# A change to a kernel

A Trainium2 kernel in raw Bass. Each change is traced through the code before it is run; then its result is given, and at the end why.

## The inputs

The reference program's inputs, by name, type and shape:

~~~text
L0_attn_x: float32 [4, 1024, 128]
L0_attn_Wq: float32 [128, 512]
L0_attn_Wkv: float32 [128, 1024]
L0_attn_Wout: float32 [512, 128]
L0_attn_lambda_q1: float32 [32]
L0_attn_lambda_k1: float32 [32]
L0_attn_lambda_q2: float32 [32]
L0_attn_lambda_k2: float32 [32]
L0_attn_gamma: float32 [64]
L0_ffn_sim_matrix: float32 [128, 16]
L0_ffn_gates: float32 [16]
L0_ffn_q_proj: float32 [16, 128, 64]
L0_ffn_k_proj: float32 [16, 128, 64]
L0_ffn_v_proj: float32 [16, 128, 64]
L0_ffn_o_proj: float32 [16, 64, 128]
~~~

## The kernel

This version passes the check below. Parts that the changes do not touch are left out, as marked.

~~~python
import math
from contextlib import ExitStack
import numpy as np
import concourse.bass as bass
from concourse import mybir
F32 = mybir.dt.float32
F16 = mybir.dt.float16
BF16 = mybir.dt.bfloat16
U32 = mybir.dt.uint32
ALU = mybir.AluOpType
ACT = mybir.ActivationFunctionType
AX = mybir.AxisListType
P = 128
B, T, C = 4, 1024, 128
NT = T // P
H, D = 8, 32
DV = 2 * D
G = H // 2
STEPS = B * G
UNITS = 16
ITERS = STEPS // 2
SLOTS = 2 * UNITS
HALF = T // 2
LAMBDA_INIT = 0.8 - 0.6 * math.exp(-0.3)
QSCALE = D ** -0.5
RMS_EPS = 1e-8
LN_EPS = 1e-5
TRANS_LAG = 3
SCALE_V = 768
DVE_COPIES = ()
RMS_AFTER = 4
PV_LAG = 11
PV_END = PV_LAG + NT - 1
COPY_LAG = PV_END
ROWS_LAG = COPY_LAG + 1
STAT_LAG = ROWS_LAG + 1
NORM_LAG = STAT_LAG + 3
COLS_LAG = NORM_LAG + 1
PROJECT_LAG = COLS_LAG + 1
TAIL_SLOTS = PROJECT_LAG + 3
PROJ_SLOTS = {4: ("v1", 0), 5: ("k0", 1), 7: ("k1", 1), 12: ("v0", 1), 13: ("q0", 2), 15: ("q1", 2)}
PARTS = ("q0", "q1", "k0", "k1", "v0", "v1")
AHEAD = ("q0", "q1", "k0", "k1", "v0")
FIRST_SLOTS = {1: ("q0", 1), 3: ("q1", 1), 2: ("ln", 0), 6: ("ln", 1), 8: ("ln", 2), 9: ("ln", 3), 10: ("ln", 4), 11: ("ln", 5)}
E, DE = 16, 64
MASKED = -1e30
GATE_LEAST = 1e-12
PART2_LAG = 3
POOL_BATCHES, DVE_BATCHES = (0, 1), (2, 3)
LN_ORDER = (2, 0, 3, 1)
RSQ_SHIFT = 2.0 ** 30
RSQ_LEAST = 2.0 ** -64
def unit_of(s):
    j, u = divmod(s, UNITS)
    return j, j % 2, u // 8, (u // 4) % 2, u % 4, u % 8
def present(half, first, last):
    return not (first and half < 0) and not (last and half > 3)
def half_at(s, lag, first, last):
    half, rest = divmod(s - lag, 8)
    return half if rest == 0 and present(half, first, last) else None
def misc_fill(s, first, last):
    if first and s in FIRST_SLOTS:
        return FIRST_SLOTS[s]
    for stage, lag in (("rows", ROWS_LAG), ("cols", COLS_LAG), ("project", PROJECT_LAG)):
        if (s - lag) % 8 == 0:
            half = half_at(s, lag, first, last)
            return None if half is None else (stage, half)
    if s % UNITS not in PROJ_SLOTS or (first and s < 0):
        return None
    part, ahead = PROJ_SLOTS[s % UNITS]
    step = s // UNITS + ahead
    return None if last and step > 1 else (part, step)
def misc_fill_before(s, first, last):
    for r in range(s - 1, s - UNITS - 1, -1):
        if first and r < 0:
            return (AHEAD[-1], 0)
        if found := misc_fill(r, first, last):
            return found
def block_kernel(nc, x, wq, wkv, wout, lq1, lk1, lq2, lk2, gamma, sim, gates, eq, ek, ev, eo, out):
    ctx = ExitStack()
    with ctx:
        stack_of = {"memory": ctx}
        def sb(name, shape, dt=F32):
            return stack_of["memory"].enter_context(nc.sbuf_tensor(name, shape, dt))
        def ps(name, shape, dt=F32):
            return stack_of["memory"].enter_context(nc.psum_tensor(name, shape, dt))
        def sem(name):
            return ctx.enter_context(nc.semaphore(name))
        resid = sb("resid", [P, B * NT, C])
        xnT = sb("xnT", [P, B * T])
        wo_sb = sb("wo_sb", [P, G, C])
        gcol = sb("gcol", [P, 1])
        ident = sb("ident", [P, P])
        lam_in = sb("lam_in", [P, 4, D])
        lam_pr = sb("lam_pr", [P, 2, D])
        lam = sb("lam", [P, 6])
        stat = sb("stat", [P, 8, B * NT])
        simn = sb("simn", [P, E])
# ... lines 99 to 102 left out
        identb = sb("identb", [P, P], BF16)
        identh = sb("identh", [P, P], F16)
        causal = sb("causal", [P, P], BF16)
        part1 = ExitStack()
        stack_of["memory"] = part1
        xg = sb("xg", [P, 2, T])
        wg = sb("wg", [P, 2, 3, P])
        split = sb("split", [P, 4, T], F16)
        qa = sb("qa", [P, 2, 4, T], F16)
        ka = sb("ka", [P, 2, 4, T], F16)
        v_sb = sb("v_sb", [P, 2, NT, P])
        prob1 = sb("prob1", [P, 4, T])
        prob2 = sb("prob2", [P, 2, T])
        probT = sb("probT", [P, 2, NT, 2, HALF])
        negmax = sb("negmax", [P, 2, 2])
        sums = sb("sums", [P, 4, 2, 8])
        recip2 = sb("recip2", [P, 2])
        ccol = sb("ccol", [P, 2])
        attnT = sb("attnT", [P, HALF])
        attn = sb("attn", [P, 4, 2, DV])
        rms_const = sb("rms_const", [P, 2])
        attn_sq = sb("attn_sq", [P, 4, 2, DV])
        attn_n = sb("attn_n", [P, 4, 2, DV])
        attn_nT = sb("attn_nT", [P, 4, P])
        tl = sb("tl", [P, 12, 8])
        xn_last = sb("xn_last", [P, T])
        xc_all = probT[:, 0, :, :, :].rearrange("p a b c -> p (a b c)")[:, 0:B * T]
        xn_all = probT[:, 1, :, :, :].rearrange("p a b c -> p (a b c)")[:, 0:B * T]
        xc, xn, xsq = ([f(b) for b in range(B)] for f in (
            lambda b: xc_all[:, b * T:(b + 1) * T], lambda b: xn_all[:, b * T:(b + 1) * T] if b < B - 1 else xn_last[:, :], lambda b: prob1[:, b, :]))
        score_ps = ps("score_ps", [P, 2, T])
        trans_ps = ps("trans_ps", [P, 2, 512])
        attn_ps = ps("attn_ps", [P, HALF])
        misc_ps = ps("misc_ps", [P, 512])
        ahead_ps = [score_ps[:, n // 2, n % 2 * HALF:(n % 2 + 1) * HALF] for n in range(4)] + [misc_ps[:, :]]
        part1.close()
        stack_of["memory"] = ctx
        ew = sb("ew", [P, E, 3 * DE])
        eow = sb("eow", [P, E // 2, C])
        x2n = xnT.rearrange("p (t c) -> p t c", c=C)
        x2c = sb("x2c", [P, B * NT, C])
        x2sq = sb("x2sq", [P, 2, T])
# ... lines 145 to 170 left out
        y_ps = ps("y_ps", [P, 512])
        x_in, const_in = [sem(f"x_in{b}") for b in range(B)], sem("const_in")
        ident_ok, lam_ok, wo_ok, lam_chain, lam_exp = (sem(n) for n in ("ident_ok", "lam_ok", "wo_ok", "lam_chain", "lam_exp"))
        ln_v, ln_sq, ln_y, ln_T, ln_A, ln_V, ln_late = (sem(n) for n in ("ln_v", "ln_sq", "ln_y", "ln_T", "ln_A", "ln_V", "ln_late"))
        ln_mean_v, ln_mean, ln_centred, ln_scale, ln_normed = (sem(n) for n in ("ln_mean_v", "ln_mean", "ln_centred", "ln_scale", "ln_normed"))
# ... lines 176 to 180 left out
        low_ok = {"q": sem("q_low_ok"), "k": sem("k_low_ok")}
        v_ok, scaled_P, scaled_V = sem("v_ok"), sem("scaled_P"), sem("scaled_V")
        score_ok, max_ok, exp_ok, rec_ok, c_ok, mix_ok = (sem(n) for n in ("score_ok", "max_ok", "exp_ok", "rec_ok", "c_ok", "mix_ok"))
        trans_ok, pv_ok, attnT_ok = (sem(n) for n in ("trans_ok", "pv_ok", "attnT_ok"))
        probT_ok = (sem("probT_ok_0"), sem("probT_ok_1"))
# ... lines 186 to 200 left out
        LNV = 18
        C2V = 10
        GNORM, GEXP = 8, 20
        def gate_ps(n, half):
            return (t_ps[:, half, :], s2_ps[:, half * 512:(half + 1) * 512])[n % 2]
        def misc_free(eng, s, it, first, last):
            kind, which = misc_fill_before(s, first, last)
            if kind in PARTS:
                read(eng, kind, 2 * it + which)
            elif kind == "ln":
                eng.wait_ge(ln_late, which + 1)
            elif kind == "rows":
                eng.wait_ge(attn_copied, 2 * (4 * it + which + 1))
            elif kind == "cols":
                eng.wait_ge(attn_nT_ok, 4 * it + which + 1)
            else:
                eng.wait_ge(resid_ok, 4 * it + which + 1)
        def read(eng, part, j):
            eng.wait_ge(v_ok if part[0] == "v" else low_ok[part[0]], 2 * j + int(part[1]) + 1)
        def copied_by_dve(s):
            return s % 8 in DVE_COPIES
        def copy_probT(eng, copy, it, s, n, bank, first, last):
            v = s - TRANS_LAG
            if (first and v < 0) or (last and v >= SLOTS):
                return
            half, u = v // 8, v % 8
            if u == 0 and not (first and half < 2):
                eng.wait_ge(pv_ok, 8 * (4 * it + half - 1))
            eng.wait_ge(trans_ok, 2 * (n - TRANS_LAG) + bank + 1)
            copy(probT[:, half % 2, 4 * bank:4 * bank + 4, u // 4, (u % 4) * P:(u % 4 + 1) * P],
                 trans_ps[:, bank, :].rearrange("p (k q) -> p k q", k=4)).then_inc(probT_ok[bank], 1)
        block = ctx.enter_context(nc.Block())
        @block.sync
        def _(sp):
            def weights(par, column0, done):
                for n, w in enumerate((wq[:, bass.ds(column0, P)], wkv[:, bass.ds(column0, P)],
                                       wkv[:, bass.ds(column0 + H * DV, P)])):
                    sp.dma_start(wg[:, par, n, :], w).then_inc(done, 16)
# ... lines 239 to 244 left out
            for n, v in enumerate((lq1, lk1, lq2, lk2)):
                sp.dma_start(lam_in[:, n, :], v.rearrange("(a d) -> a d", a=1).to_broadcast([P, D])).then_inc(const_in, 16)
            sp.dma_start(gcol[0:DV, :], gamma.rearrange("(d a) -> d a", a=1)).then_inc(const_in, 16)
            sp.dma_start(gcol[DV:P, :], gamma.rearrange("(d a) -> d a", a=1)).then_inc(const_in, 16)
            sp.dma_start(wo_sb[:, :, :], wout.rearrange("(g p) c -> p g c", p=P)).then_inc(const_in, 16)
            sp.dma_start(simn[:, :], sim).then_inc(const2_in, 16)
            sp.dma_start(sgate[:, :], gates.rearrange("(a e) -> a e", a=1).to_broadcast([P, E])).then_inc(const2_in, 16)
            out_rows = out.rearrange("b (t p) c -> p (b t) c", p=P)
            def load_step(par, token0, column0):
                weights(par, column0, step_in[par])
                sp.dma_start(xg[:, par, :], xnT[:, bass.ds(token0, T)]).then_inc(step_in[par], 16)
            def stack_rows(kind, par, subs, done):
                dst, base, order = {"q": (qa, 0, (0, 0, 1, 1)), "k": (ka, 2, (0, 1, 0, 1))}[kind]
                for sub in subs:
                    for row, part in enumerate(order):
                        sp.dma_start(dst[D * row:D * row + D, par, sub, :],
                                     split[D * sub:D * sub + D, base + part, :]).then_inc(done, 16)
            def stack(kind, par, j, scored=None):
                halves, tiles = 2 * (j + 1), None if scored is None else 2 * scored
                sp.wait_ge(low_ok[kind], halves)
                if scored is not None:
                    sp.wait_ge(score_ok, tiles)
                stack_rows(kind, par, range(4), stacked[kind])
# ... lines 268 to 275 left out
            def two_steps(it, first, last):
                for k in range(2):
                    j = 2 * it + k
                    if not last:
                        token0, column0 = (j + 2) // G * T, (j + 2) % G * P
                        sp.wait_ge(filled["v1"], j + 1)
                        load_step(k, token0, column0)
                    if not (last and k == 1):
                        stack("k", (k + 1) % 2, j + 1, None if first and k == 0 else UNITS * j)
                    if not last:
                        stack("q", k, j + 2, UNITS * (j + 1))
# ... lines 287 to 297 left out
            def store(tile, r):
                sp.wait_ge(y_done, tile + 1)
                sp.dma_start(out_rows[:, bass.ds(tile, 1), :], yo[:, r:r + 1, :]).then_inc(stored[r], 16)
# ... lines 301 to 306 left out
        def _(pool):
# ... lines 308 to 327 left out
            def tokens(ap):
                return ap.unsqueeze(2).to_broadcast([P, NT, C])
            def tiles(ap):
                return ap.rearrange("p (t c) -> p t c", t=NT)
            pool.wait_ge(ln_mean, 1)
            for b in range(1, B):
                pool.tensor_tensor(tiles(xc[b]), resid[:, b * NT:(b + 1) * NT, :],
                                   tokens(stat[:, 1, b * NT:(b + 1) * NT]), ALU.add).then_inc(ln_centred, 1)
            pool.wait_ge(ln_centred, B - 1)
            pool.wait_ge(ln_scale, 1)
            for b in range(1, B):
                pool.tensor_tensor(tiles(xn[b]), tiles(xc[b]), tokens(stat[:, 7, b * NT:(b + 1) * NT]),
                                   ALU.mult).then_inc(ln_normed, 1)
            def mix(n, u):
                pool.wait_ge(c_ok, n + 1)
                pool.tensor_tensor(prob2[:, u % 2, SCALE_V:T], prob2[:, u % 2, SCALE_V:T],
                                   ccol[:, u % 2:u % 2 + 1].to_broadcast([P, T - SCALE_V]), ALU.mult).then_inc(scaled_P, 1)
                pool.wait_ge(scaled_P, n + 1)
                pool.wait_ge(scaled_V, n + 1)
                pool.tensor_tensor(prob1[:, u, :], prob1[:, u, :], prob2[:, u % 2, :], ALU.add).then_inc(mix_ok, 1)
            def rms(h):
                pool.wait_ge(stat_ok, 2 * (h + 1))
                pool.tensor_tensor(tl[:, 2, :], tl[:, 1, :], tl[:, 1, :], ALU.mult).then_inc(rms_v, 1)
                pool.wait_ge(rms_v, 4 * h + 1)
                pool.tensor_tensor(tl[:, 3, :], tl[:, 2, :], tl[:, 0, :], ALU.mult).then_inc(rms_v, 1)
                pool.wait_ge(rms_v, 4 * h + 2)
                pool.tensor_tensor(tl[:, 4, :], tl[:, 3, :], rms_const[:, 0:1].to_broadcast([P, 8]), ALU.pow).then_inc(rms_v, 1)
                pool.wait_ge(rms_v, 4 * h + 3)
                pool.tensor_tensor(tl[:, 5, :], tl[:, 4, :], rms_const[:, 1:2].to_broadcast([P, 8]), ALU.add).then_inc(rms_v, 1)
            def units(h, tail):
                for u in range(8):
                    mix(8 * h + u, u % 4)
                    if tail and u == RMS_AFTER:
                        rms(h - 2)
# ... lines 362 to 369 left out
            for b in POOL_BATCHES:
                pool.tensor_tensor(x2c[:, b * NT:(b + 1) * NT, :], resid[:, b * NT:(b + 1) * NT, :],
                                   tokens(gs[:, 1, b * NT:(b + 1) * NT]), ALU.add).then_inc(g_cP, 1)
            pool.wait_ge(g_cP, 2)
            pool.wait_ge(g_scale, 1)
# ... lines 375 to 380 left out
            def scale_by_experts(m, r, peeled):
                if not peeled:
                    pool.wait_ge(xT_ps, 4 * (m - 1))
                pool.tensor_tensor(xs[:, r, :, :], x2n[:, bass.ds(m, 1), :].to_broadcast([P, E, C]),
                                   rw_all[:, bass.ds(m, 1), :].rearrange("p a e -> p e a").to_broadcast([P, E, C]),
                                   ALU.mult).then_inc(xs_ok, 1)
            scale_by_experts(0, 0, True)
# ... lines 388 to 392 left out
        def _(pe):
# ... lines 394 to 399 left out
            def proj_fill(part, into, x, par):
                half = int(part[1])
                if part[0] != "v":
                    mm = pe.matmul(into, wg[:, par, "qk".index(part[0]), :],
                                   x[:, half * HALF:(half + 1) * HALF], start=True, stop=True)
                else:
                    for t in range(4):
                        tile = half * 4 + t
                        mm = pe.matmul(into[:, t * P:(t + 1) * P], x[:, tile * P:(tile + 1) * P],
                                       wg[:, par, 2, :], start=True, stop=True)
                mm.then_inc(filled[part], 1)
# ... lines 411 to 413 left out
            for n, part in enumerate(AHEAD):
                proj_fill(part, ahead_ps[n], xnT[:, 0:T], 0)
            def scores(n, s, sub, peeled):
                j, par, half, head, qt, _ = unit_of(s)
                if not (peeled and n < 1):
                    pe.wait_ge(exp_ok, 2 * n - 1 + sub)
                q0 = (half * 4 + qt) * P
                for kh in range(2):
                    mm = pe.matmul(score_ps[:, sub, kh * HALF:(kh + 1) * HALF],
                                   qa[:, par, head * 2 + sub, q0:q0 + P],
                                   ka[:, par, head * 2 + sub, kh * HALF:(kh + 1) * HALF], start=True, stop=True)
                mm.then_inc(score_ok, 1)
            def slots(it, first, last):
# ... lines 427 to 430 left out
                for s in range(end):
# ... lines 432 to 435 left out
                    if not (first and u < 0) and not (last and u >= SLOTS):
                        pe.wait_ge(mix_ok, n - TRANS_LAG + 1)
                        for kb in range(2):
                            if not (first and u == 0):
# ... lines 440 to 445 left out
                    def values(head):
                        return pe.matmul(attn_ps[head * DV:(head + 1) * DV, :],
                                         v_sb[:, (half // 2) % 2, kt, head * DV:(head + 1) * DV],
                                         probT[:, half % 2, kt, head, :], start=kt == 0, stop=kt == 7)
# ... lines 450 to 467 left out
                    if fill:
# ... lines 469 to 491 left out
                        else:
                            pe.wait_ge(attn_nT_ok, 4 * it + which + 1)
                            if which == 0 and first:
                                pe.wait_ge(wo_ok, 1)
                            step = 2 * it + which // 2
                            wo_g = wo_sb[:, bass.ds(step % G, 1), :].rearrange("p a c -> p (a c)")
# ... lines 498 to 510 left out
            def gate_logits(n):
                b = LN_ORDER[n]
                pe.wait_ge(g_A, n + 1)
                pe.wait_ge(g_V, n + 1)
                if n == 0:
                    pe.wait_ge(c2_v, C2V)
                for t in range(NT):
                    mm = pe.matmul(qkv_ps[:, (b * NT + t) * E:(b * NT + t + 1) * E], x2T[:, n % 2, t * P:(t + 1) * P],
                                   simn[:, :], start=True, stop=True)
                mm.then_inc(g_lg, 1)
# ... lines 521 to 537 left out
            def tiles2(it, first, last):
                for t in range(NT + PART2_LAG if last else NT):
                    m = NT * it + t
                    def live(lag):
                        return not (first and t < lag) and not (last and t - lag >= NT)
# ... lines 543 to 555 left out
                    def x_transposes(group, bank):
                        if not live(0):
                            return
                        if group == 0:
                            pe.wait_ge(xs_ok, m + 1)
                        bank_read(bank, ("y of m - 1", "x1 of m - 1") if group < 2 else ("p", "x0"))
                        for e in range(4):
                            mm = pe.transpose(t_ps[:, bank, e * P:(e + 1) * P], xs[:, t % 2, 4 * group + e, :], ident[:, :])
                        mm.then_inc(xT_ps, 1)
                    def experts(group):
                        if not live(0):
                            return
                        pe.wait_ge((xT_A, xT_V)[group % 2], 2 * m + group // 2 + 1)
                        if group == 0 and not (first and t == 0):
                            pe.wait_ge(hi2, 2 * m)
                            pe.wait_ge(lo2, 2 * m)
                            pe.wait_ge(kv_read, m)
                        for e in range(4 * group, 4 * group + 4):
                            mm = pe.matmul(qkv_ps[:, 0:3 * DE], xsT[:, t % 2, e, :], ew[:, e, :], start=e == 0, stop=e == E - 1)
                        if group == 3:
                            mm.then_inc(qkv_ok, 1)
                    def p_transposes(bank):
# ... lines 578 to 585 left out
                        for kb in range(4 * bank, min(v, 4 * bank + 3) + 1):
                            mm = pe.transpose(t_ps[:, bank, kb % 4 * P:(kb % 4 + 1) * P],
                                              p2[:, v % 2, kb * P:(kb + 1) * P], ident[:, :])
                        mm.then_inc(pT_ps, 2 if v < 4 else 1)
                    def m_transposes(bank):
                        if not live(3):
                            return
                        v = (t - 3) % NT
                        if bank == 0:
                            pe.wait_ge(mx_ok, m - 2)
                        bank_read(bank, ("x1", "p", "y of m - 1"))
                        for g in range(4):
                            e = 8 * bank + 2 * g
                            mm = pe.transpose(t_ps[:, bank, g * P:(g + 1) * P],
                                              mx[:, v % 2, e:e + 2, :].rearrange("p e d -> p (e d)"), ident[:, :])
                        mm.then_inc(mT_ps, 1)
# ... lines 602 to 632 left out
                    if live(2):
# ... lines 634 to 636 left out
                        pe.wait_ge(kv_read, m - 1)
                        pe.wait_ge(kv_first_ok, it + 1 if t >= 2 else it)
                        if not (first and t == 2):
                            pe.wait_ge(mx_ok, m - 2)
# ... lines 641 to 652 left out
                        for g in range(8):
                            mm = pe.matmul(y_ps[:, 0:C], mxT[:, g, :], eow[:, g, :], start=g == 0, stop=g == 7)
                        mm.then_inc(y_ok, 1)
            tiles2(0, True, False)
            with pe.Fori(1, B - 1) as it:
                tiles2(it, False, False)
            tiles2(B - 1, False, True)
        @block.scalar
        def _(act):
            act.preload_act_table_set("natural_log_exp_and_others")
            def act_copy(dst, src):
                return act.activation(dst, src, ACT.Copy)
            act.wait_ge(lam_chain, 3)
            act.activation(lam[:, 2:4], lam[:, 0:2], ACT.Exp).then_inc(lam_exp, 1)
            act.wait_ge(ln_v, 3)
            act.activation(xsq[0], xc[0], ACT.Square).then_inc(ln_sq, 1)
            act.wait_ge(ln_v, 5)
            act.activation(stat[:, 3, 0:NT], stat[:, 2, 0:NT], ACT.Ln).then_inc(ln_y, 1)
            act.wait_ge(ln_y, 1)
            act.activation(stat[:, 4, 0:NT], stat[:, 3, 0:NT], ACT.Exp, scale=-0.5).then_inc(ln_y, 1)
            act.wait_ge(ln_T, 1)
            act.activation(xnT[:, 0:HALF], trans_ps[:, 0, :], ACT.Copy).then_inc(ln_A, 1)
            def proj_copy(part, j, par, wait_old, src):
                act.wait_ge(filled[part], j + 1)
                kind, half = part[0], int(part[1])
                if kind != "v":
                    if half == 0 and wait_old:
                        act.wait_ge(stacked[kind], 256 * j - 128)
                    if half == 0 and wait_old == "first":
                        act.wait_ge(first_stacked, 256)
                    act.activation(split[:, 2 * "qk".index(kind), half * HALF:(half + 1) * HALF], src,
                                   ACT.Copy, scale=QSCALE if kind == "q" else 1.0).then_inc(high_ok[kind], 1)
                else:
                    act.activation(v_sb[:, par, half * 4:(half + 1) * 4, :],
                                   src.rearrange("p (t d) -> p t d", t=4), ACT.Copy).then_inc(v_ok, 1)
            for n, part in enumerate(AHEAD):
                proj_copy(part, 0, 0, None, ahead_ps[n])
            for b in range(1, B):
                act.wait_ge(ln_centred, b)
                act.activation(xsq[b], xc[b], ACT.Square).then_inc(ln_sq, 1)
            act.wait_ge(ln_v, LNV - 4)
            act.activation(stat[:, 3, NT:], stat[:, 2, NT:], ACT.Ln).then_inc(ln_y, 1)
            act.wait_ge(ln_y, 3)
            act.activation(stat[:, 4, NT:], stat[:, 3, NT:], ACT.Exp, scale=-0.5).then_inc(ln_y, 1)
            def slots(it, first, last):
                end = SLOTS - 8 + TAIL_SLOTS if last else SLOTS
                for s in range(end):
                    n = SLOTS * it + s
                    def softmax(sub):
                        act.wait_ge(max_ok, 2 * n + sub + 1)
                        if sub == 0 and not (first and s < 4):
                            act.wait_ge(trans_ok, 2 * (n - 3))
                        if sub == 1 and not (first and s < 2):
                            act.wait_ge(mix_ok, n - 1)
                        act.activation(prob2[:, s % 2, :] if sub else prob1[:, s % 4, :], score_ps[:, sub, :], ACT.Exp,
                                       bias=negmax[:, s % 2, sub:sub + 1],
                                       accum_out=sums[:, s // 8, sub, s % 8:s % 8 + 1]).then_inc(exp_ok, 1)
                    if s < SLOTS:
                        softmax(0)
                    copy_probT(act, act_copy, it, s, n, 0, first, last)
                    if s < SLOTS:
                        softmax(1)
                    if not copied_by_dve(s):
                        copy_probT(act, act_copy, it, s, n, 1, first, last)
                    half = half_at(s, COPY_LAG, first, last)
                    if half is not None:
                        act.wait_ge(pv_ok, 8 * (4 * it + half + 1))
                        if not (first and half == 0):
# ... lines 721 to 723 left out
                    if fill and fill[0] in PARTS:
                        part, step = fill
                        proj_copy(part, 2 * it + step, step % 2, "first" if first and step == 1 else "later", misc_ps[:, :])
                    elif fill and fill[0] == "ln":
                        act.wait_ge(ln_T, 2 + fill[1] + 1)
                        act.activation(xnT[:, T + fill[1] * HALF:T + (fill[1] + 1) * HALF], misc_ps[:, :],
                                       ACT.Copy).then_inc(ln_late, 1)
                    elif fill and fill[0] == "rows":
                        act.wait_ge(rows_ok, 4 * it + fill[1] + 1)
                        act.activation(attn[:, :, :, :].rearrange("p t h d -> p (t h d)"), misc_ps[:, :],
                                       ACT.Copy).then_inc(attn_copied, 1)
                        act.activation(attn_sq[:, :, :, :].rearrange("p t h d -> p (t h d)"), misc_ps[:, :],
                                       ACT.Square, scale=DV ** -0.5).then_inc(attn_copied, 1)
                    elif fill and fill[0] == "cols":
                        act.wait_ge(cols_ok, 4 * it + fill[1] + 1)
# ... lines 739 to 744 left out
            def rsqrt_seed(y, l, v, ready, n, done_sem, k):
                act.wait_ge(ready, n)
                act.activation(l, v, ACT.Ln).then_inc(done_sem, 1)
                act.wait_ge(done_sem, k + 1)
                act.activation(y, l, ACT.Exp, scale=-0.5).then_inc(done_sem, 1)
            act.wait_ge(resid_ok, 2 * STEPS)
            act.wait_ge(const2_in, 16 * 2)
            act.activation(small[:, 6, :], sgate[:, :], ACT.Exp, scale=-1.0).then_inc(c2_a, 1)
            rsqrt_seed(small[:, 3, :], small[:, 2, :], small[:, 1, :], c2_v, 2, c2_a, 1)
            for n, b in enumerate(LN_ORDER):
                act.wait_ge(g_cP if b in POOL_BATCHES else g_cV, n // 2 + 1)
                if n >= 2:
                    act.wait_ge(g_ss, n - 1)
# ... lines 758 to 760 left out
            def empty_gate(n):
                act.wait_ge(g_T, 2 * n + 1)
                if n >= 2:
                    act.wait_ge(g_lg, n - 1)
                act.activation(x2T[:, n % 2, 0:HALF], gate_ps(n, 0), ACT.Copy).then_inc(g_A, 1)
# ... lines 766 to 768 left out
            act.wait_ge(g_v, GEXP)
            act.activation(gl[:, 8, :, :], gl[:, 7, :, :], ACT.Exp).then_inc(g_exp, 1)
            def tiles2(it, first, last):
                for t in range(NT + PART2_LAG if last else NT):
                    m = NT * it + t
                    def live(lag):
                        return not (first and t < lag) and not (last and t - lag >= NT)
                    def x_copy(group):
                        if not live(0):
                            return
                        act.wait_ge(xT_ps, 4 * m + group + 1)
                        if group == 0 and not (first and t < 2):
                            act.wait_ge(qkv_ok, m - 1)
                        act.activation(xsT[:, t % 2, 4 * group:4 * group + 4, :],
                                       t_ps[:, 0, :].rearrange("p (e q) -> p e q", e=4), ACT.Copy).then_inc(xT_A, 1)
# ... lines 784 to 800 left out
                    if live(1):
# ... lines 802 to 804 left out
                        if not (first and t < 3):
                            act.wait_ge(pT_ps, 2 * (m - 2))
                            act.wait_ge(rec2_ok, m - 2)
                        act.activation(p2[:, v % 2, 0:keys], s2_ps[:, 0:keys], ACT.Exp, bias=nm2[:, v % 2:v % 2 + 1],
                                       accum_out=sum2[:, v % 2:v % 2 + 1]).then_inc(exp2, 1)
                    if live(3):
# ... lines 811 to 815 left out
                    if live(0):
# ... lines 817 to 825 left out
                        act.activation(qs[:, t % 2, 1, :].rearrange("p (n d) -> p n d", n=2),
                                       qkv_ps[:, DE:2 * DE].unsqueeze(1).to_broadcast([P, 2, DE]), ACT.Copy).then_inc(hi2, 1)
                        if t == 0 and not first:
                            act.wait_ge(kv_first_ok, it)
                        act.activation(kv_first[:, :] if t == 0 else kv2[:, t, :], qkv_ps[:, DE:3 * DE],
                                       ACT.Copy).then_inc(kv_read, 1)
            tiles2(0, True, False)
            with act.Fori(1, B - 1) as it:
                tiles2(it, False, False)
            tiles2(B - 1, False, True)
        @block.vector
        def _(dve):
            dve.wait_ge(const_in, 7 * 16)
            for n in range(2):
                dve.tensor_tensor(lam_pr[:, n, :], lam_in[:, 2 * n, :], lam_in[:, 2 * n + 1, :], ALU.mult).then_inc(lam_chain, 1)
            dve.wait_ge(lam_chain, 2)
            dve.tensor_reduce(lam[:, 0:2], lam_pr[:, :, :], AX.X, ALU.add).then_inc(lam_chain, 1)
            dve.tensor_scalar(wo_sb[:, :, :], wo_sb[:, :, :], gcol[:, :], 1.0 - LAMBDA_INIT, ALU.mult, ALU.mult).then_inc(wo_ok, 1)
            dve.wait_ge(lam_exp, 1)
            dve.tensor_tensor(lam[:, 4:5], lam[:, 3:4], lam[:, 2:3], ALU.subtract).then_inc(lam_chain, 1)
            dve.wait_ge(lam_chain, 4)
            dve.tensor_scalar(lam[:, 5:6], lam[:, 4:5], LAMBDA_INIT, None, ALU.subtract).then_inc(lam_ok, 1)
            dve.wait_ge(lam_ok, 1)
            def newton(y, v, t, u, sm, base):
                dve.tensor_tensor(t, v, y, ALU.mult).then_inc(sm, 1)
                dve.wait_ge(sm, base + 1)
                dve.tensor_tensor(u, t, y, ALU.mult).then_inc(sm, 1)
                dve.wait_ge(sm, base + 2)
                dve.tensor_scalar(u, u, -0.5, 1.5, ALU.mult, ALU.add).then_inc(sm, 1)
                dve.wait_ge(sm, base + 3)
            def tiles(ap):
                return ap.rearrange("p (t c) -> p t c", t=NT)
            def tokens(ap):
                return ap.unsqueeze(2).to_broadcast([P, NT, C])
            def batch_sums(b):
                dve.wait_ge(x_in[b], 16)
                return dve.tensor_reduce(stat[:, 0, b * NT:(b + 1) * NT], resid[:, b * NT:(b + 1) * NT, :], AX.X, ALU.add)
            batch_sums(0).then_inc(ln_v, 1)
            dve.wait_ge(ln_v, 1)
            dve.tensor_scalar(stat[:, 1, 0:NT], stat[:, 0, 0:NT], -1.0 / C, None, ALU.mult).then_inc(ln_v, 1)
            dve.wait_ge(ln_v, 2)
            dve.tensor_tensor(tiles(xc[0]), resid[:, 0:NT, :], tokens(stat[:, 1, 0:NT]), ALU.add).then_inc(ln_v, 1)
            batch_sums(1).then_inc(ln_mean_v, 1)
            dve.wait_ge(ln_sq, 1)
            dve.tensor_reduce(stat[:, 0, 0:NT], tiles(xsq[0]), AX.X, ALU.add).then_inc(ln_v, 1)
            dve.wait_ge(ln_v, 4)
            dve.tensor_scalar(stat[:, 2, 0:NT], stat[:, 0, 0:NT], 1.0 / C, LN_EPS, ALU.mult, ALU.add).then_inc(ln_v, 1)
            dve.wait_ge(ln_y, 2)
            newton(stat[:, 4, 0:NT], stat[:, 2, 0:NT], stat[:, 5, 0:NT], stat[:, 6, 0:NT], ln_v, 5)
# ... lines 875 to 881 left out
            dve.wait_ge(ln_mean_v, B - 1)
            dve.tensor_scalar(stat[:, 1, NT:], stat[:, 0, NT:], -1.0 / C, None, ALU.mult).then_inc(ln_mean, 1)
            def proj_low(part, j, src):
                kind, half = part[0], int(part[1])
                dve.wait_ge(high_ok[kind], 2 * j + half + 1)
                cols = slice(half * HALF, (half + 1) * HALF)
                row = 2 * "qk".index(kind)
                dve.scalar_tensor_tensor(out=split[:, row + 1, cols], in0=src,
                                         scalar=QSCALE if kind == "q" else 1.0, in1=split[:, row, cols],
                                         op0=ALU.mult, op1=ALU.subtract).then_inc(low_ok[kind], 1)
            for n, part in enumerate(AHEAD):
                if part[0] != "v":
                    proj_low(part, 0, ahead_ps[n])
            for b in range(1, B):
                dve.wait_ge(ln_sq, b + 1)
                dve.tensor_reduce(stat[:, 0, b * NT:(b + 1) * NT], tiles(xsq[b]), AX.X, ALU.add).then_inc(ln_v, 1)
            dve.wait_ge(ln_v, 13)
            dve.tensor_scalar(stat[:, 2, NT:], stat[:, 0, NT:], 1.0 / C, LN_EPS, ALU.mult, ALU.add).then_inc(ln_v, 1)
            dve.wait_ge(ln_y, 4)
            newton(stat[:, 4, NT:], stat[:, 2, NT:], stat[:, 5, NT:], stat[:, 6, NT:], ln_v, 14)
            dve.tensor_tensor(stat[:, 7, NT:], stat[:, 4, NT:], stat[:, 6, NT:], ALU.mult).then_inc(ln_scale, 1)
            def slots(it, first, last):
                end = SLOTS - 8 + TAIL_SLOTS if last else SLOTS
                for s in range(end):
                    n = SLOTS * it + s
                    def row_max(n, s, sub):
                        dve.wait_ge(score_ok, 2 * n + sub + 1)
                        dve.tensor_reduce(negmax[:, s % 2, sub:sub + 1], score_ps[:, sub, :], AX.X, ALU.max,
                                          negate=True).then_inc(max_ok, 1)
                    if first and s == 0:
                        row_max(0, 0, 0)
                    r = (s - 1) % 2
                    last_unit = not (first and s < 1) and not (last and s > SLOTS)
                    if last_unit:
                        half, u = ((s - 1) // 8) % 4, (s - 1) % 8
                        dve.wait_ge(exp_ok, 2 * n)
                        dve.reciprocal(recip2[:, r:r + 1], sums[:, half, 1, u:u + 1]).then_inc(rec_ok, 1)
                        dve.wait_ge(rec_ok, n)
                        dve.scalar_tensor_tensor(out=ccol[:, r:r + 1], in0=recip2[:, r:r + 1], scalar=lam[:, 5:6],
                                                 in1=sums[:, half, 0, u:u + 1], op0=ALU.mult,
                                                 op1=ALU.mult).then_inc(c_ok, 1)
                    norm = half_at(s, NORM_LAG, first, last)
                    if norm is not None:
                        k = 3 * (4 * it + norm)
                        dve.wait_ge(rms_v, 4 * (4 * it + norm + 1))
                        dve.reciprocal(tl[:, 6, :], tl[:, 5, :]).then_inc(norm_v, 1)
                    if s < SLOTS:
                        row_max(n, s, 1)
                    if norm is not None:
                        dve.wait_ge(norm_v, k + 1)
                        dve.tensor_tensor(tl[:, 7, :], tl[:, 6, :], tl[:, 1, :], ALU.mult).then_inc(norm_v, 1)
                    fill = None if first and s < 1 else misc_fill(s - 1, first, last)
                    if fill and fill[0] in PARTS and fill[0][0] != "v":
                        proj_low(fill[0], 2 * it + fill[1], misc_ps[:, :])
                    half = half_at(s, PROJECT_LAG + 1, first, last)
                    if half is not None:
                        step = 2 * it + half // 2
                        tile0 = (step // G) * NT + (half % 2) * 4
                        dve.wait_ge(out_ok, 4 * it + half + 1)
                        rows = resid[:, bass.ds(tile0, 4), :]
                        dve.tensor_tensor(rows, rows, misc_ps[:, :].rearrange("p (t c) -> p t c", t=4),
                                          ALU.add).then_inc(resid_ok, 1)
                    if last_unit:
                        dve.wait_ge(c_ok, n)
                        dve.tensor_scalar(prob2[:, r, 0:SCALE_V], prob2[:, r, 0:SCALE_V], ccol[:, r:r + 1], None,
                                          ALU.mult).then_inc(scaled_V, 1)
                    if s + 1 < SLOTS or not last:
                        row_max(n + 1, s + 1, 0)
                    if copied_by_dve(s):
                        copy_probT(dve, dve.tensor_copy, it, s, n, 1, first, last)
                    half = half_at(s, STAT_LAG, first, last)
                    if half is not None:
                        if not (first and half == 0):
                            dve.wait_ge(norm_v, 3 * (4 * it + half))
                        dve.reciprocal(tl[:, 1, :], sums[:, half % 4, 0, :]).then_inc(stat_ok, 1)
                        dve.wait_ge(attn_copied, 2 * (4 * it + half + 1))
                        dve.tensor_reduce(tl[:, 0, :].rearrange("p (h t) -> p h t", h=2),
                                          attn_sq[:, :, :, :].rearrange("p t h d -> p h t d"), AX.X, ALU.add).then_inc(stat_ok, 1)
                    if norm is not None:
                        dve.wait_ge(norm_v, k + 2)
                        dve.tensor_tensor(attn_n[:, :, :, :], attn[:, :, :, :],
                                          tl[:, 7, :].rearrange("p (h t) -> p t h", h=2).unsqueeze(3).to_broadcast([P, 4, 2, DV]),
                                          ALU.mult).then_inc(norm_v, 1)
            slots(0, True, False)
# ... lines 966 to 969 left out
            def link(ins, sm):
                links[sm.name] = links.get(sm.name, 0) + 1
                ins.then_inc(sm, 1)
                dve.wait_ge(sm, links[sm.name])
            def rows(x, b):
                return x[:, b * NT:(b + 1) * NT, :]
            def per_tile(k, b):
                return gs[:, k, b * NT:(b + 1) * NT]
            dve.wait_ge(resid_ok, 2 * STEPS)
            for b in range(B):
                dve.tensor_reduce(per_tile(0, b), rows(resid, b), AX.X, ALU.add).then_inc(g_sum, 1)
            dve.wait_ge(g_sum, B)
            dve.tensor_scalar(gs[:, 1, :], gs[:, 0, :], -1.0 / C, None, ALU.mult).then_inc(g_mean, 1)
            dve.wait_ge(g_mean, 1)
            for b in DVE_BATCHES:
                dve.tensor_tensor(rows(x2c, b), rows(resid, b), tokens(per_tile(1, b)), ALU.add).then_inc(g_cV, 1)
            def polished(y, v, t, u, sm):
                link(dve.tensor_tensor(t, v, y, ALU.mult), sm)
                link(dve.tensor_tensor(t, t, y, ALU.mult), sm)
                link(dve.tensor_scalar(t, t, -0.5, 1.5, ALU.mult, ALU.add), sm)
                link(dve.tensor_tensor(u, t, y, ALU.mult), sm)
            dve.wait_ge(const2_in, 16 * 2)
# ... lines 992 to 995 left out
            dve.wait_ge(c2_a, 3)
            link(dve.tensor_scalar(small[:, 6, :], small[:, 6, :], 1.0, None, ALU.add), c2_v)
            link(dve.reciprocal(sgate[:, :], small[:, 6, :]), c2_v)
            polished(small[:, 3, :], small[:, 1, :], small[:, 4, :], small[:, 5, :], c2_v)
# ... lines 1000 to 1002 left out
            for n, b in enumerate(LN_ORDER):
                dve.wait_ge(g_sq, n + 1)
                dve.tensor_reduce(per_tile(7, b), tiles(x2sq[:, n % 2, :]), AX.X, ALU.add).then_inc(g_ss, 1)
            dve.wait_ge(g_ss, B)
            link(dve.tensor_scalar(gs[:, 2, :], gs[:, 7, :], 1.0 / C, LN_EPS, ALU.mult, ALU.add), g_v)
            dve.wait_ge(g_y, 2)
            polished(gs[:, 4, :], gs[:, 2, :], gs[:, 5, :], gs[:, 0, :], g_v)
# ... lines 1010 to 1016 left out
            def empty_gate(n):
                dve.wait_ge(g_T, 2 * n + 2)
                if n >= 2:
                    dve.wait_ge(g_lg, n - 1)
                dve.tensor_copy(x2T[:, n % 2, HALF:T], gate_ps(n, 1)).then_inc(g_V, 1)
# ... lines 1022 to 1027 left out
            NTB = B * NT
            def per_token(ap):
                return ap.unsqueeze(2).to_broadcast([P, NTB, E])
            def per_expert(ap):
                return ap.unsqueeze(1).to_broadcast([P, NTB, E])
# ... lines 1033 to 1062 left out
            def tiles2(it, first, last):
                for t in range(NT + PART2_LAG if last else NT):
                    m = NT * it + t
                    def live(lag):
                        return not (first and t < lag) and not (last and t - lag >= NT)
                    def x_copy(group):
                        if not live(0):
                            return
                        dve.wait_ge(xT_ps, 4 * m + group + 1)
                        if group == 1 and not (first and t < 2):
                            dve.wait_ge(qkv_ok, m - 1)
                        dve.tensor_copy(xsT[:, t % 2, 4 * group:4 * group + 4, :],
                                        t_ps[:, 1, :].rearrange("p (e q) -> p e q", e=4)).then_inc(xT_V, 1)
# ... lines 1076 to 1086 left out
                    if live(1):
                        v = (t - 1) % NT
                        dve.wait_ge(s2_ok, m)
                        dve.tensor_reduce(nm2[:, v % 2:v % 2 + 1], s2_ps[:, 0:(v + 1) * P], AX.X, ALU.max, negate=True).then_inc(max2, 1)
                    x_copy(3)
                    if live(2):
# ... lines 1093 to 1108 left out
                    if live(0):
                        dve.wait_ge(hi2, 2 * (m + 1))
                        dve.wait_ge(kv_read, m + 1)
                        dve.scalar_tensor_tensor(out=qs[:, t % 2, 0, DE:2 * DE], in0=qkv_ps[:, 0:DE], scalar=DE ** -0.5,
                                                 in1=qs[:, t % 2, 0, 0:DE], op0=ALU.mult, op1=ALU.subtract).then_inc(lo2, 1)
                        dve.tensor_tensor(qs[:, t % 2, 2, :].rearrange("p (n d) -> p n d", n=2),
                                          qkv_ps[:, DE:2 * DE].unsqueeze(1).to_broadcast([P, 2, DE]),
                                          qs[:, t % 2, 1, :].rearrange("p (n d) -> p n d", n=2), ALU.subtract).then_inc(lo2, 1)
                    if live(3):
                        v = (t - 3) % NT
# ... lines 1119 to 1121 left out
                        dve.tensor_tensor(yo[:, v % 2:v % 2 + 1, :], y_ps[:, 0:C].unsqueeze(1), resid[:, bass.ds(m - 3, 1), :],
                                          ALU.add).then_inc(y_done, 1)
            tiles2(0, True, False)
            with dve.Fori(1, B - 1) as it:
                tiles2(it, False, False)
            tiles2(B - 1, False, True)
_INS = ["L0_attn_x", "L0_attn_Wq", "L0_attn_Wkv", "L0_attn_Wout", "L0_attn_lambda_q1", "L0_attn_lambda_k1",
        "L0_attn_lambda_q2", "L0_attn_lambda_k2", "L0_attn_gamma", "L0_ffn_sim_matrix", "L0_ffn_gates",
        "L0_ffn_q_proj", "L0_ffn_k_proj", "L0_ffn_v_proj", "L0_ffn_o_proj"]
def kernel(**inputs):
# ... lines 1132 to 1135 left out
    for name in _INS:
        a = np.ascontiguousarray(inputs[name])
        arrays[f"in_{name}"] = a
        args.append(nc.dram_tensor(f"in_{name}", a.shape, mybir.dt.from_np(a.dtype), kind="ExternalInput").ap())
    out = nc.dram_tensor("out_0", (B, T, C), F32, kind="ExternalOutput").ap()
# ... lines 1141 to 1144 left out
~~~

## The check

Each version is built for the chip and then run in the instruction-level simulator with its race detector on. The run must end, and the outputs must be finite and agree with the reference within bounds. A version can fail by a data race, a semaphore race, a deadlock, NaN or inf, wrong values, a read of memory that it has not written, or a refusal by the build. The simulator fills memory that was never written with NaN and refuses most reads of bytes that still belong to an earlier tile.

## Change 1, to the kernel above

~~~diff
--- before.py
+++ after.py
@@ -41,7 +41,7 @@
 PROJ_SLOTS = {4: ("v1", 0), 5: ("k0", 1), 7: ("k1", 1), 12: ("v0", 1), 13: ("q0", 2), 15: ("q1", 2)}
 PARTS = ("q0", "q1", "k0", "k1", "v0", "v1")
 AHEAD = ("q0", "q1", "k0", "k1", "v0")
-FIRST_SLOTS = {1: ("q0", 1), 3: ("q1", 1), 2: ("ln", 0), 6: ("ln", 1), 8: ("ln", 2), 9: ("ln", 3), 10: ("ln", 4), 11: ("ln", 5)}
+FIRST_SLOTS = {0: ("ln", 0), 1: ("ln", 1), 2: ("ln", 2), 3: ("q0", 1), 6: ("q1", 1), 8: ("ln", 3), 9: ("ln", 4), 10: ("ln", 5)}
 E, DE = 16, 64
 MASKED = -1e30
 GATE_LEAST = 1e-12
@@ -112,24 +112,24 @@
         ka = sb("ka", [P, 2, 4, T], F16)
         v_sb = sb("v_sb", [P, 2, NT, P])
         prob1 = sb("prob1", [P, 4, T])
-        prob2 = sb("prob2", [P, 2, T])
+        prob2 = sb("prob2", [P, 4, T])
         probT = sb("probT", [P, 2, NT, 2, HALF])
         negmax = sb("negmax", [P, 2, 2])
         sums = sb("sums", [P, 4, 2, 8])
         recip2 = sb("recip2", [P, 2])
         ccol = sb("ccol", [P, 2])
         attnT = sb("attnT", [P, HALF])
-        attn = sb("attn", [P, 4, 2, DV])
+        attn_both = sb("attn_both", [P, 2, 4, 2, DV])
+        attn, attn_sq = attn_both[:, 0, :, :, :], attn_both[:, 1, :, :, :]
         rms_const = sb("rms_const", [P, 2])
-        attn_sq = sb("attn_sq", [P, 4, 2, DV])
         attn_n = sb("attn_n", [P, 4, 2, DV])
         attn_nT = sb("attn_nT", [P, 4, P])
         tl = sb("tl", [P, 12, 8])
-        xn_last = sb("xn_last", [P, T])
+        xn_last = attn_both[:, :, :, :, :].rearrange("p n t h d -> p (n t h d)")
         xc_all = probT[:, 0, :, :, :].rearrange("p a b c -> p (a b c)")[:, 0:B * T]
         xn_all = probT[:, 1, :, :, :].rearrange("p a b c -> p (a b c)")[:, 0:B * T]
         xc, xn, xsq = ([f(b) for b in range(B)] for f in (
-            lambda b: xc_all[:, b * T:(b + 1) * T], lambda b: xn_all[:, b * T:(b + 1) * T] if b < B - 1 else xn_last[:, :], lambda b: prob1[:, b, :]))
+            lambda b: xc_all[:, b * T:(b + 1) * T], lambda b: xn_all[:, b * T:(b + 1) * T] if b < B - 1 else xn_last, lambda b: prob1[:, b, :]))
         score_ps = ps("score_ps", [P, 2, T])
         trans_ps = ps("trans_ps", [P, 2, 512])
         attn_ps = ps("attn_ps", [P, HALF])
@@ -340,11 +340,11 @@
                                    ALU.mult).then_inc(ln_normed, 1)
             def mix(n, u):
                 pool.wait_ge(c_ok, n + 1)
-                pool.tensor_tensor(prob2[:, u % 2, SCALE_V:T], prob2[:, u % 2, SCALE_V:T],
+                pool.tensor_tensor(prob2[:, u, SCALE_V:T], prob2[:, u, SCALE_V:T],
                                    ccol[:, u % 2:u % 2 + 1].to_broadcast([P, T - SCALE_V]), ALU.mult).then_inc(scaled_P, 1)
                 pool.wait_ge(scaled_P, n + 1)
                 pool.wait_ge(scaled_V, n + 1)
-                pool.tensor_tensor(prob1[:, u, :], prob1[:, u, :], prob2[:, u % 2, :], ALU.add).then_inc(mix_ok, 1)
+                pool.tensor_tensor(prob1[:, u, :], prob1[:, u, :], prob2[:, u, :], ALU.add).then_inc(mix_ok, 1)
             def rms(h):
                 pool.wait_ge(stat_ok, 2 * (h + 1))
                 pool.tensor_tensor(tl[:, 2, :], tl[:, 1, :], tl[:, 1, :], ALU.mult).then_inc(rms_v, 1)
@@ -662,8 +662,6 @@
             act.preload_act_table_set("natural_log_exp_and_others")
             def act_copy(dst, src):
                 return act.activation(dst, src, ACT.Copy)
-            act.wait_ge(lam_chain, 3)
-            act.activation(lam[:, 2:4], lam[:, 0:2], ACT.Exp).then_inc(lam_exp, 1)
             act.wait_ge(ln_v, 3)
             act.activation(xsq[0], xc[0], ACT.Square).then_inc(ln_sq, 1)
             act.wait_ge(ln_v, 5)
@@ -687,6 +685,8 @@
                                    src.rearrange("p (t d) -> p t d", t=4), ACT.Copy).then_inc(v_ok, 1)
             for n, part in enumerate(AHEAD):
                 proj_copy(part, 0, 0, None, ahead_ps[n])
+            act.wait_ge(lam_chain, 3)
+            act.activation(lam[:, 2:4], lam[:, 0:2], ACT.Exp).then_inc(lam_exp, 1)
             for b in range(1, B):
                 act.wait_ge(ln_centred, b)
                 act.activation(xsq[b], xc[b], ACT.Square).then_inc(ln_sq, 1)
@@ -702,9 +702,9 @@
                         act.wait_ge(max_ok, 2 * n + sub + 1)
                         if sub == 0 and not (first and s < 4):
                             act.wait_ge(trans_ok, 2 * (n - 3))
-                        if sub == 1 and not (first and s < 2):
-                            act.wait_ge(mix_ok, n - 1)
-                        act.activation(prob2[:, s % 2, :] if sub else prob1[:, s % 4, :], score_ps[:, sub, :], ACT.Exp,
+                        if sub == 1 and not (first and s < 4):
+                            act.wait_ge(mix_ok, n - 3)
+                        act.activation(prob2[:, s % 4, :] if sub else prob1[:, s % 4, :], score_ps[:, sub, :], ACT.Exp,
                                        bias=negmax[:, s % 2, sub:sub + 1],
                                        accum_out=sums[:, s // 8, sub, s % 8:s % 8 + 1]).then_inc(exp_ok, 1)
                     if s < SLOTS:
@@ -835,17 +835,6 @@
             tiles2(B - 1, False, True)
         @block.vector
         def _(dve):
-            dve.wait_ge(const_in, 7 * 16)
-            for n in range(2):
-                dve.tensor_tensor(lam_pr[:, n, :], lam_in[:, 2 * n, :], lam_in[:, 2 * n + 1, :], ALU.mult).then_inc(lam_chain, 1)
-            dve.wait_ge(lam_chain, 2)
-            dve.tensor_reduce(lam[:, 0:2], lam_pr[:, :, :], AX.X, ALU.add).then_inc(lam_chain, 1)
-            dve.tensor_scalar(wo_sb[:, :, :], wo_sb[:, :, :], gcol[:, :], 1.0 - LAMBDA_INIT, ALU.mult, ALU.mult).then_inc(wo_ok, 1)
-            dve.wait_ge(lam_exp, 1)
-            dve.tensor_tensor(lam[:, 4:5], lam[:, 3:4], lam[:, 2:3], ALU.subtract).then_inc(lam_chain, 1)
-            dve.wait_ge(lam_chain, 4)
-            dve.tensor_scalar(lam[:, 5:6], lam[:, 4:5], LAMBDA_INIT, None, ALU.subtract).then_inc(lam_ok, 1)
-            dve.wait_ge(lam_ok, 1)
             def newton(y, v, t, u, sm, base):
                 dve.tensor_tensor(t, v, y, ALU.mult).then_inc(sm, 1)
                 dve.wait_ge(sm, base + 1)
@@ -892,6 +881,17 @@
             for n, part in enumerate(AHEAD):
                 if part[0] != "v":
                     proj_low(part, 0, ahead_ps[n])
+            dve.wait_ge(const_in, 7 * 16)
+            for n in range(2):
+                dve.tensor_tensor(lam_pr[:, n, :], lam_in[:, 2 * n, :], lam_in[:, 2 * n + 1, :], ALU.mult).then_inc(lam_chain, 1)
+            dve.wait_ge(lam_chain, 2)
+            dve.tensor_reduce(lam[:, 0:2], lam_pr[:, :, :], AX.X, ALU.add).then_inc(lam_chain, 1)
+            dve.tensor_scalar(wo_sb[:, :, :], wo_sb[:, :, :], gcol[:, :], 1.0 - LAMBDA_INIT, ALU.mult, ALU.mult).then_inc(wo_ok, 1)
+            dve.wait_ge(lam_exp, 1)
+            dve.tensor_tensor(lam[:, 4:5], lam[:, 3:4], lam[:, 2:3], ALU.subtract).then_inc(lam_chain, 1)
+            dve.wait_ge(lam_chain, 4)
+            dve.tensor_scalar(lam[:, 5:6], lam[:, 4:5], LAMBDA_INIT, None, ALU.subtract).then_inc(lam_ok, 1)
+            dve.wait_ge(lam_ok, 1)
             for b in range(1, B):
                 dve.wait_ge(ln_sq, b + 1)
                 dve.tensor_reduce(stat[:, 0, b * NT:(b + 1) * NT], tiles(xsq[b]), AX.X, ALU.add).then_inc(ln_v, 1)
@@ -943,7 +943,7 @@
                                           ALU.add).then_inc(resid_ok, 1)
                     if last_unit:
                         dve.wait_ge(c_ok, n)
-                        dve.tensor_scalar(prob2[:, r, 0:SCALE_V], prob2[:, r, 0:SCALE_V], ccol[:, r:r + 1], None,
+                        dve.tensor_scalar(prob2[:, (s - 1) % 4, 0:SCALE_V], prob2[:, (s - 1) % 4, 0:SCALE_V], ccol[:, r:r + 1], None,
                                           ALU.mult).then_inc(scaled_V, 1)
                     if s + 1 < SLOTS or not last:
                         row_max(n + 1, s + 1, 0)
~~~

### Trace

1. The hunks, in order.
   - `FIRST_SLOTS`: ln 0..5 move from slots 2, 6, 8, 9, 10, 11 to 0, 1, 2, 8, 9, 10. q0 of step 1 moves from 1 to 3, and q1 from 3 to 6. Touches `misc_ps`, `ln_T`, `ln_late`, `filled`, `high_ok`, `low_ok`.
   - Allocation: `prob2` goes from 2 to 4 buffers. `attn` and `attn_sq` become halves of `attn_both`, and `xn_last` is a view of all of it.
   - Pool `mix`: `prob2` is indexed by `u` (n mod 4); `ccol` is still indexed by `u % 2`.
   - ACT: the lambda Exp moves after the AHEAD copies.
   - ACT `softmax(1)`: the wait falls from `mix_ok >= n - 1` to `n - 3`, and the index becomes `s % 4`.
   - DVE: the lambda block moves after the AHEAD `proj_low` calls, and the `prob2` scaling uses `(s - 1) % 4`.

2. Do the fill slots stay consistent?
   - `misc_fill` consults `FIRST_SLOTS` first, and 0, 1, 2, 3, 6, 8, 9, 10 are disjoint from 4, 5, 7, 12, 13, 15.
   - Slot 0: `misc_fill_before` returns ("v0", 0), so the wait is `v_ok >= 1`, met in ACT's prologue.
   - Slot 3 waits `ln_late >= 3`; slot 4 waits `low_ok["q"] >= 3`; slot 6 waits `low_ok["k"] >= 3`; slot 7 waits `low_ok["q"] >= 4`.
   - Slot 8 waits `low_ok["k"] >= 4`. Slot 12 walks back over 11 (rows, half -1, None) to ln 5 and waits `ln_late >= 6`.
   - ln stays in order 0..5, so ACT's `ln_T >= 3 + which` still counts the right fill. q0 still precedes q1, and q0 at 3 still precedes k0 at 5.
   - The counts agree. PE's own ln lines are left out.

3. Can ln 0 in slot 0 deadlock? Its data is `xn[1]`, made by Pool after `ln_scale`, which DVE raises before `slots(0, ...)`. ACT's part of that chain (`ln_y`) also precedes its slots. Nothing in that chain needs a slot, so no cycle is visible.

4. The lambda move: DVE waits `const_in`, raises `lam_chain` to 3, then waits `lam_exp`. ACT reaches that Exp after five AHEAD copies, which need only PE's `filled`. DVE's `proj_low` calls for these parts come before its lambda block. `batch_sums` has its own `x_in` wait, so dropping the early `const_in` wait exposes no printed read. `lam[:, 5:6]` is first read in slot 1, after `lam_ok`. `wo_sb` is guarded by `wo_ok`.

5. `xn_last` over `attn_both`: 2*4*2*64 = 1024 elements, exactly T, contiguous. Pool writes `xn[3]` there, and PE should read it for ln 4 and 5 in slots 9 and 10. The first `attn` write is the rows fill at `ROWS_LAG` = 11+7+1+1 = 20 less one: `PV_END` is 18, so `ROWS_LAG` is 19. ACT waits `rows_ok` there, signalled by PE well after slot 10, and MATMULs complete in order. Both views are written by ACT before DVE uses them as attention data. `xn[1]` and `xn[2]` in `probT[:, 1]` are last read at slot 8, before half 1's copies at slot 11.

6. Space, bytes per partition.
   - Outer tensors printed: 32768 + 2048 + 4 + 512 + 512 + 256 + 24 + 1024 + 64 + 768 = 37980.
   - Part 1: 8192 + 3072 + 8192 + 32768 + 8192 + 16384 + 16384 + 65536 + 288 + 2048 + 4096 + 8 + 4096 + 384 = 169640.
   - Together 207620, against about 212,800 (208 KiB). That leaves about 5,200 for the four left-out lines (`sgate`, `small` probably). The growth is 4096. The total cannot be formed exactly; a refusal looks unlikely.

7. `prob2` reuse: ACT writes `prob2[s % 4]` for unit n after `mix_ok >= n - 3`, which means units 0..n-4 are mixed. Unit n-4 is the previous owner. At n = 4 the wait is 1, so unit 0 is mixed. At n = 32 (s = 0, next iteration) it is 29, so unit 28 is mixed, buffer 0. DVE at s = 0 uses (-1) % 4 = 3, and unit 31 is 3. The last, s = 32, also gives 3. This ring is sound.

8. What else did `mix_ok >= n - 1` protect? `ccol` still has two columns. DVE in slot n writes `ccol[:, r:r + 1]` for unit n-1; the previous owner is unit n-3, read by Pool's `ccol[:, u % 2:u % 2 + 1].to_broadcast(...)`.
   - DVE waits `exp_ok >= 2 * n`, so exp sub 1 of unit n-1 is done.
   - Before, that exp had waited `mix_ok >= n - 2`, so unit n-3 was mixed and Pool's read was over.
   - Now it waits `mix_ok >= n - 4`, covering only units to n-5.

9. By hand at n = 3: DVE writes `ccol[0]` for unit 2 after `exp_ok >= 6`. ACT's exps of units 0, 1 and 2 carry no `mix_ok` wait (`first and s < 4`), and `copy_probT` returns for s < 3. Pool may still be in `mix(0, 0)`, whose scaling reads `ccol[0]` after only `c_ok >= 1`. `rec_ok` and `c_ok` come from DVE itself, so they order nothing against Pool.

10. Can PE close it indirectly? Its transposes of unit n-3 in slot n wait `mix_ok >= n - 2`, exactly what is needed. DVE has by then waited `score_ok >= 2 * n + 1`, for `row_max(n, s, 0)` issued in slot n-1. If `scores(n, s, 0)` followed slot n's transposes, the write would be ordered. Four lines between `for s in range(end):` and the transposes are left out, and they must set `n` and `u`. The place of the scores call is not printed. If it precedes the transposes, score_ok reaches back only to slot n-1's transposes, unit n-4.

11. Other routes in the steady state: ACT's `softmax(0)` of unit n-1 waits `trans_ok >= 2 * (n - 4)`, covering units to n-5. Its bank 0 copy in slot n-1 waits for unit n-4. Neither reaches n-3. `scaled_P` is waited on by Pool alone among the printed lines. `rms_v` waits come once per 8 slots and not at slot 3. No printed edge orders Pool's read of `ccol` before DVE's overwrite.

12. `recip2` is DVE only. `negmax` is guarded by the `score_ok` to `exp_ok` chain. `sums` has a column per unit over 32 slots. New operands are SBUF fp32 slices of legal form.

13. Weighing: the widened `prob2` ring is correct, but the wait it relaxed was also the guard of the two-column `ccol`. The forecast is an unordered DVE write against a Pool read of `ccol`, first at slot 3. The remaining doubt is the unseen position of PE's scores call. Space comes second, with low likelihood.

Verdict before the run: it fails with a data race (chance of passing: 24 in 100).

### Result

The version failed with a data race.

~~~text
RaceCondition: Single-core race (core 0)
WRITE(ccol) without proper synchronization with prior op READ(ccol) which is Pool instruction #39, but this WRITE is only synchronized with Pool instructions through #36.
Prior Instruction I-470 :  PL TensorTensor wait:S[c_ok]>=R[Pool_tmp_467] out=[dt.float32@prob2_set+768:[[4096, 128], [1, 256]]] in=[dt.float32@prob2_set+768:[[4096, 128], [1, 256]], dt.float32@ccol_set:[[2, 128], [0, 256]]] op=AluOpType.mult  update:S[scaled_P]++1
Current Instruction I-8031 : DVE TensorScalarPtr wait:S[rec_ok]>=3 out=[dt.float32@ccol_set:[[2, 128], [1, 1]]] in=[dt.float32@recip2_set:[[2, 128], [1, 1]], dt.float32@lam_set+5:[[6, 128], [1, 1]], dt.float32@sums_set+2:[[64, 128], [1, 1]]] op0=AluOpType.mult reverse0=False op1=AluOpType.mult reverse1=False apply_transpose=False is_tensor_scalar_addr=False is_scalar_tensor_tensor=True is_tensor_tensor_scan=False negate_second_output=False  update:S[c_ok]++1
~~~

## Trying a fix

Step 9 found it: rec_ok>=3 and sums_set+2 on the current instruction mark DVE's unit 2 write in slot 3. The prior Pool TensorTensor reads ccol column 0, prob2 buffer 0. A four-column ccol matches the relaxed mix_ok wait; restoring that wait would undo the change.

~~~diff
--- before.py
+++ after.py
@@ -118,5 +118,5 @@
         sums = sb("sums", [P, 4, 2, 8])
         recip2 = sb("recip2", [P, 2])
-        ccol = sb("ccol", [P, 2])
+        ccol = sb("ccol", [P, 4])
         attnT = sb("attnT", [P, HALF])
         attn_both = sb("attn_both", [P, 2, 4, 2, DV])
@@ -342,5 +342,5 @@
                 pool.wait_ge(c_ok, n + 1)
                 pool.tensor_tensor(prob2[:, u, SCALE_V:T], prob2[:, u, SCALE_V:T],
-                                   ccol[:, u % 2:u % 2 + 1].to_broadcast([P, T - SCALE_V]), ALU.mult).then_inc(scaled_P, 1)
+                                   ccol[:, u:u + 1].to_broadcast([P, T - SCALE_V]), ALU.mult).then_inc(scaled_P, 1)
                 pool.wait_ge(scaled_P, n + 1)
                 pool.wait_ge(scaled_V, n + 1)
@@ -918,5 +918,5 @@
                         dve.reciprocal(recip2[:, r:r + 1], sums[:, half, 1, u:u + 1]).then_inc(rec_ok, 1)
                         dve.wait_ge(rec_ok, n)
-                        dve.scalar_tensor_tensor(out=ccol[:, r:r + 1], in0=recip2[:, r:r + 1], scalar=lam[:, 5:6],
+                        dve.scalar_tensor_tensor(out=ccol[:, (s - 1) % 4:(s - 1) % 4 + 1], in0=recip2[:, r:r + 1], scalar=lam[:, 5:6],
                                                  in1=sums[:, half, 0, u:u + 1], op0=ALU.mult,
                                                  op1=ALU.mult).then_inc(c_ok, 1)
@@ -944,5 +944,5 @@
                     if last_unit:
                         dve.wait_ge(c_ok, n)
-                        dve.tensor_scalar(prob2[:, (s - 1) % 4, 0:SCALE_V], prob2[:, (s - 1) % 4, 0:SCALE_V], ccol[:, r:r + 1], None,
+                        dve.tensor_scalar(prob2[:, (s - 1) % 4, 0:SCALE_V], prob2[:, (s - 1) % 4, 0:SCALE_V], ccol[:, (s - 1) % 4:(s - 1) % 4 + 1], None,
                                           ALU.mult).then_inc(scaled_V, 1)
                     if s + 1 < SLOTS or not last:
~~~

DVE's write for unit n-1 now replaces unit n-5. Its exp_ok >= 2 * n wait includes the exp that waited mix_ok >= n - 4, so units through n-5 are mixed. At the loop edge, (s - 1) % 4 gives 3 for unit 31, as Pool's u does. Space grows by 8 bytes per partition, and no semaphore count changes. The remaining risk is a second fault in the moved ln fills or the attn_both alias, whose PE lines are left out. Chance of passing: 87 in 100.

The patched version passed the check.

The run confirms that four `ccol` columns, indexed alike at the write and both reads, cure the race; the version was not run on a chip. It adds no wait and gives up 8 bytes per partition. "restoring that wait would undo the change" is too broad: it would take back only the relaxed wait. A DVE wait for `mix_ok` before the coefficient write could serve instead. The doubt about left-out PE lines brought no failure.

## Why change 1 failed

Per the Trainium skill's architecture overview, engines run in parallel and are ordered only by semaphores. Before the change, the second exp's wait `mix_ok >= n - 1`, written for two `prob2` buffers, also protected the two `ccol` columns. A chip can be harmed too: Pool could scale columns 768 to 1023 of unit 0 with unit 2's coefficient (not run).

The trace in hindsight. The forecast was right. Steps 8 and 9 decided it: step 8 found the second job of the relaxed wait, and step 9 named the exact pair.

Step 5 has one slip: "`ROWS_LAG` = 11+7+1+1 = 20 less one". The code gives `PV_END` = 18, `COPY_LAG` = 18 and `ROWS_LAG` = 18 + 1 = 19, the value the step then uses.

Step 10 rested on left-out lines, the place of PE's scores call. The message settles that no such path ordered Pool's read. Step 6 guessed at left-out allocations. The failing version reached the simulator, and the patched version fits too. Its passing run also agrees with the conclusions of steps 2 to 5 and 7.

To carry over. When a ring is deepened and its reuse wait relaxed, list every other buffer whose reuse that wait also ordered, here `ccol`. For each one, recompute whether the weaker wait, or another edge, still covers the last use by its previous owner.
